# A change to a kernel

A Trainium2 kernel in Tile. Each change is traced through the code before it is run; then its result is given, and at the end why.

## The inputs

From the reference program:

~~~python
kernel_name = 'mk_sandwich_d1_jaxref_r8_fc04b2'
~~~

The reference program's inputs, by name, type and shape:

~~~text
L0_attn_hidden_states: float32 [4, 512, 256]
L0_attn_in_proj_w: float32 [1024, 256]
L0_attn_conv_w: float32 [512, 4]
L0_attn_conv_b: float32 [512]
L0_attn_x_proj_w: float32 [48, 512]
L0_attn_dt_proj_w: float32 [512, 16]
L0_attn_dt_proj_b: float32 [512]
L0_attn_A: float32 [512, 16]
L0_attn_D: float32 [512]
L0_attn_out_proj_w: float32 [256, 512]
L0_ffn_w_router: float32 [256, 16]
L0_ffn_we1: float32 [16, 256, 128]
L0_ffn_we3: float32 [16, 256, 128]
L0_ffn_we2: float32 [16, 128, 256]
L0_ffn_ws1: float32 [256, 512]
L0_ffn_ws3: float32 [256, 512]
L0_ffn_ws2: float32 [512, 256]
~~~

## The kernel

This version passes the check below. Parts that the changes do not touch are left out, as marked.

~~~python
from contextlib import ExitStack
import concourse.bass as bass
import concourse.tile as tile
from concourse import mybir
from concourse.bass import ts
from concourse.masks import make_identity
from concourse._compat import with_exitstack
F32 = mybir.dt.float32
AF = mybir.ActivationFunctionType
ALU = mybir.AluOpType
AX = mybir.AxisListType
P = 128
B, L, D = 4, 512, 256
DI = 512
NS = 16
R = 16
KC = 4
E, H, HS = 16, 128, 512
TOPK = 4
EPS = 1e-5
CD = D // P
CI = DI // P
U = 256
NU = U // P
UB = L // U
N = B * UB
SS = 4
CS = P // SS
SG = NS // SS
CG = P // CS
NJ = 2
CP = CG // NJ
CSL = SG * CP
SLOTS = CI * CSL
YS = 2 * CP
FR = 42
START = 16
CH = HS // H
EX = CH + E
EB = 2
NB = EX // EB
MS = R + 1 + 2 * NS
RINGS = dict(
    x=3, xr=2, xn=1, xn_t=3, xp=3, sig=2, xt=4, gate=2, ssm=2, dt=1, u=2, mv=6, rstd=6,
    tail=4, bt=2, ct=2, xg=2, rep=3, delta=3, h=3, dbx=3, hc=11, yg=2, o=1, xn2=1, xn_t2=2, lg=2,
    cw=2, cw_t=1, w13=3, w2=4, cwb=4, th=2, g=3, q=2, res=1, f=1, y=1, h1=1, h3=1, po=1,
)
SHIFTS = dict(
)
PATIENCE = dict(
)
GROUPS = dict(
    fA=(1, "x stats rstd norm transpose evict"),
    fB=(1, "pad0 in tail conv sigmoid silu xg0"),
    fC=(1, "x_proj ssm store_bc dt softplus inputs rep"),
    fD=(1, "gin gsig gate xg1"),
    exps=(SLOTS, "exps"),
# ... lines 58 to 76 left out
GROUP_OF = {kind: (g, per) for g, (per, kinds) in GROUPS.items() for kind in kinds.split()}
def shift_of(name):
    kind = name[0] + str(name[2]) if name[0] == "xg" else name[0]
    g, per = GROUP_OF[kind]
    n = name[1] // per
    return SHIFTS[g][n] if g in SHIFTS else 0.0, PATIENCE[g][n] if g in PATIENCE else 0.1
class Plan:
    ACROSS = {
# ... lines 85 to 90 left out
    OTHER = dict(PE=0.15, DVE=0.15, ACT=0.15, POOL=0.15, SP=0.1)
    LAND, RATE = 2.5, 250.0
    TILED, SWITCH = ("sum", "conv", "x_proj", "dt"), 0.1
    BUSY = dict(POOL=5.35, ACT=0.35, SP=6.0)
    def __init__(self, bufs):
        self.bufs, self.tasks, self.names, self.users = bufs, [], {}, {}
    def add(self, name, eng, dur, rank, fn, deps=(), alloc=(), uses=(), kb=0, done=None):
        shift, patience = shift_of(name)
        rank += shift
# ... lines 100 to 109 left out
    def order(self):
        free, landed, was_tiled = dict(self.BUSY), 0.0, False
        filled = {ring: [] for ring in self.bufs}
        waits = {}
        after = {}
# ... lines 115 to 120 left out
        def seen(d, t):
            across = self.ACROSS[d["eng"]]
            return d["done"] if d["done"] is not None else d["end"] + across.get(t["eng"], self.OTHER[d["eng"]])
        def start(t):
            at = free.get(t["eng"], 0.0)
            for d in t["deps"]:
                at = max(at, seen(d, t))
            for ring, _ in t["alloc"]:
                if len(filled[ring]) >= self.bufs[ring]:
                    for d in self.users[filled[ring][-self.bufs[ring]]]:
                        if "end" not in d:
                            return None
                        if d["eng"] != t["eng"]:
                            at = max(at, seen(d, t))
            return at
        while ready:
            first = [t for t in ready if t["done"] is not None]
            if first:
                t = first[0]
                at = 0.0
            else:
                can = [(at, t) for t in ready for at in (start(t),) if at is not None]
                soonest, t = min(can, key=lambda c: (c[0], c[1]["rank"]))
                at, t = min(
# ... lines 145 to 151 left out
            t["end"] = at + t["dur"]
            if t["eng"] == "PE":
                tiled = t["name"][0] in self.TILED
                t["end"] += self.SWITCH * (tiled != was_tiled)
                was_tiled = tiled
            if t["done"] is not None:
                t["end"] = t["done"]
            else:
                free[t["eng"]] = t["end"]
            if t["kb"] and t["done"] is None:
                landed = max(landed, t["end"]) + t["kb"] / self.RATE
                t["end"] = landed + self.LAND
            if t["done"] is None:
                out.append(t)
            for d in after.get(t["at"], ()):
                waits[d["at"]] -= 1
                if not waits[d["at"]]:
                    ready.append(d)
        left = [t["name"] for t in self.tasks if "end" not in t]
        assert not left, left[:20]
        return out
@with_exitstack
def mamba_then_moe(ctx: ExitStack, tc: tile.TileContext, a: dict, out: bass.AP):
    nc = tc.nc
    V, S, G, T = nc.vector, nc.scalar, nc.gpsimd, nc.tensor
    PSUM = bass.MemoryType.PSUM
    ctx.enter_context(tc.manual_schedule())
    const = ctx.enter_context(tc.tile_pool(name="const", bufs=1))
    stat = ctx.enter_context(tc.tile_pool(name="stat", bufs=6))
    work = ctx.enter_context(tc.tile_pool(name="work", bufs=1))
    dram = ctx.enter_context(tc.tile_pool(name="dram", bufs=N, space=bass.MemoryType.DRAM))
    ps_e = ctx.enter_context(tc.tile_pool(name="ps_e", bufs=RINGS["h"], space=PSUM))
    ps = ctx.enter_context(tc.tile_pool(name="ps", bufs=1, space=PSUM))
    x_in = a["x"].rearrange("b (h i p) d -> p (b h) i d", p=P, i=NU)
    out_v = out.rearrange("b (h i p) d -> p (b h) i d", p=P, i=NU)
    xs, xr = {}, {}
    def load_x(n, what=xs, nm="x"):
        what[n] = work.tile([P, NU, D], F32, name=nm, bufs=RINGS[nm])
        nc.sync.dma_start(out=what[n], in_=x_in[:, n])
    xs[0] = work.tile([P, NU, D], F32, name="x", bufs=3)
    nc.sync.dma_start(out=xs[0][:, 0], in_=x_in[:, 0, 0])
    nc.scalar.dma_start(out=xs[0][:, 1], in_=x_in[:, 0, 1])
    w_in = const.tile([P, CD, 2 * DI], F32, name="w_in")
    w_in_v = a["w_in"].rearrange("(k p) e -> p k e", p=P)
    nc.scalar.dma_start(out=w_in[:, :, 0:DI], in_=w_in_v[:, :, 0:DI])
    chan = const.tile([P, CI, KC + 2], F32, name="chan")
    nc.sync.dma_start(out=chan, in_=a["chan"].rearrange("(c p) k -> p c k", p=P))
    load_x(1)
    w_x = const.tile([P, CI, P // 2], F32, name="w_x")
    nc.sync.dma_start(out=w_x, in_=a["w_x"].rearrange("(c p) k -> p c k", p=P))
    one_row = const.tile([P, 1], F32, name="one_row")
    nc.sync.dma_start(out=one_row, in_=a["one_row"])
    w_dt = const.tile([P, DI], F32, name="w_dt")
    for h in range(2):
        nc.sync.dma_start(out=w_dt[h * P // 2 : h * P // 2 + R + 1, :], in_=a["w_dt"])
    a_rep = const.tile([P, CI, SG, CG], F32, name="a_rep")
    nc.sync.dma_start(out=a_rep, in_=a["a_rep"])
    nc.scalar.dma_start(out=w_in[:, :, DI:], in_=w_in_v[:, :, DI:])
    rsel = work.tile([P, CG, P], F32, name="w2", bufs=4)
    nc.sync.dma_start(out=rsel, in_=a["rsel"])
    load_x(2)
    w_out = const.tile([P, CI, D], F32, name="w_out")
    nc.sync.dma_start(out=w_out, in_=a["w_out"].rearrange("(c p) d -> p c d", p=P))
    w_r = const.tile([P, CD, E], F32, name="w_r")
    nc.sync.dma_start(out=w_r, in_=a["w_router"].rearrange("(k p) e -> p k e", p=P))
    ident = const.tile([P, P], F32, name="ident")
    make_identity(nc, ident)
    mhalf = const.tile([P, NU], F32, name="mhalf")
    G.memset(mhalf, -0.5)
    zero = const.tile([P, 1], F32, name="zero")
    G.memset(zero, 0.0)
    spare = const.tile([P, 1], F32, name="spare")
    S.activation(spare, zero, AF.Exp)
    def warm(n, bank):
        t = ps.tile([P, P], F32, name=bank)
        for _ in range(n):
            T.matmul(t, ident, ident, start=True, stop=True)
    warm(20, "f")
    sel = const.tile([P, CS], F32, name="sel")
    V.tensor_reduce(sel, ident.rearrange("p (m s) -> p m s", s=SS), AX.X, ALU.add)
    hb = const.tile([P, CI], F32, name="hb")
    V.tensor_scalar(hb, chan[:, :, KC], 0.5, None, ALU.mult)
    ident2 = const.tile([P, P // 2], F32, name="ident2")
    V.tensor_tensor(ident2, ident[:, : P // 2], ident[:, P // 2 :], ALU.add)
    taps = const.tile([P, CI, KC, P // 2], F32, name="taps")
    def make_taps():
        for c in range(CI):
            for k in range(KC):
                V.tensor_scalar_mul(taps[:, c, k, :], ident2, chan[:, c, k : k + 1])
    carry = const.tile([P, CI, SG, CG], F32, name="carry")
    conv_b = [chan[:, c, KC : KC + 1] for c in range(CI)]
    d_skip = [chan[:, c, KC + 1 : KC + 2] for c in range(CI)]
    def stats_of(t):
        st = stat.tile([P, 2, 3], F32, name="st", bufs=RINGS["mv"])
        V.bn_stats(st.rearrange("p i k -> p (i k)"), t.rearrange("p i d -> p d i"))
        return st
    def rstd_of(st, eps=EPS):
        rstd = stat.tile([P, NU], F32, name="rstd")
        off = stat.tile([P, NU], F32, name="off")
        G.tensor_scalar(rstd, st[:, :, 2], 1.0 / D, eps, ALU.mult, ALU.add)
        G.tensor_scalar(off, st[:, :, 1], -1.0, None, ALU.mult)
        G.tensor_tensor(rstd, rstd, mhalf, ALU.pow)
        G.tensor_tensor(off, off, rstd, ALU.mult)
        return off, rstd
    def normalize(dst, srcs, mr):
        for i, s in enumerate(srcs):
            S.activation(
                dst[:, i, :], s, AF.Identity, bias=mr[0][:, i : i + 1], scale=mr[1][:, i : i + 1]
            )
    def tiles_of(t):
        return [t[:, i, :] for i in range(NU)]
    plan = Plan(RINGS)
    add = plan.add
    live, q = {}, {}
    tails = {}
    for n in range(N):
        live[n] = {}
    reps, xgs, ygs, deltas, expo, dbxs, hcs, ys = {}, {}, {}, {}, {}, {}, {}, {}
    def ring(pool, shape, nm):
        return pool.tile(shape, F32, name=nm, bufs=RINGS[nm])
    def new_dram(n):
        u = live[n]
        u["xg"] = dram.tile([CI, P, 2, U], F32, name="xg")
        u["bc"] = dram.tile([2, SS, SG, U], F32, name="bc")
        u["rep"] = dram.tile([CI, P, 2, U], F32, name="rep")
    def to_xg(n, w, m, t):
        nc.sync.dma_start(out=live[n]["xg"][ts(m, 2), :, w].rearrange("j p t -> p j t"), in_=t)
    def to_rep(n, m, w, t):
        nc.sync.dma_start(out=live[n]["rep"][ts(m, 2), :, w].rearrange("j p t -> p j t"), in_=t)
    def in_parts(n, m, t):
        q["in", n, m] = t
        for j in range(2):
            for k in range(CD):
                T.matmul(
                    t[:, j, :], w_in[:, k, ts(2 * m + j, P)], q["xn_t", n][:, k, :],
                    start=k == 0, stop=k == CD - 1,
                )
                yield
    def in_proj(n, m, bank):
        for _ in in_parts(n, m, ps.tile([P, 2, U], F32, name=bank)):
            pass
    def conv(n, m, banks):
        t = q["conv", n, m] = [ps.tile([P, U], F32, name=b) for b in banks]
        q["sig", n, m] = ring(work, [P, 2, U], "sig")
        q["xt", n, m] = ring(work, [P, 2, U], "xt")
        half = [slice(r * P // 2, (r + 1) * P // 2) for r in range(2)]
        for k in range(KC):
            for j in range(2):
                for r in range(2):
                    T.matmul(
                        t[j][half[r ^ j], :], taps[half[r], 2 * m + j, k, :],
                        q["pad", n, m][half[r], j, k : k + U], start=k == 0, stop=k == KC - 1,
                    )
    def sigmoid(n, m):
        t = q["sig", n, m]
        for j in range(2):
            S.activation(
                t[:, j, :], q["conv", n, m][j], AF.Tanh,
                scale=0.5, bias=hb[:, 2 * m + j : 2 * m + j + 1],
            )
        S.activation(t, t, AF.Copy, scale=0.5, bias=0.5)
    def silu(n, m):
        t = q["xt", n, m]
        for j in range(2):
            V.scalar_tensor_tensor(
                t[:, j, :], q["conv", n, m][j], conv_b[2 * m + j], q["sig", n, m][:, j, :],
                ALU.add, ALU.mult,
            )
    def x_proj(n, bank, between=lambda c: None):
        t = q["x", n] = ps.tile([P, U // 2], F32, name=bank)
        q["ssm", n] = ring(work, [P, U // 2], "ssm")
        for c in range(CI):
            for h in range(2):
                T.matmul(
                    t[ts(h, P // 2), :], w_x[:, c, :], q["xt", n, c // 2][:, c % 2, ts(h, U // 2)],
                    start=c == 0, stop=c == CI - 1,
                )
            if c % 2:
                between(c)
    def ssm(n):
        S.activation(q["ssm", n], q["x", n], AF.Identity, bias=one_row)
    def store_bc(n):
        dst = live[n]["bc"].rearrange("w s g t -> (w s g) t")
        for h in range(2):
            src = q["ssm", n][h * P // 2 + R + 1 : h * P // 2 + MS, :]
            nc.sync.dma_start(out=dst[:, ts(h, U // 2)], in_=src)
    def dt_proj(n, banks):
        t = q["dt", n] = [ps.tile([P, CI, U // 2], F32, name=b) for b in banks]
        q["sp", n] = ring(work, [P, CI, U], "dt")
        for c in range(CI):
            for h in range(2):
                rows = slice(h * P // 2, h * P // 2 + R + 1)
                T.matmul(
                    t[h][:, c, :], w_dt[rows, ts(c, P)], q["ssm", n][rows, :], start=True, stop=True
                )
    def softplus(n):
        for h in range(2):
            S.activation(q["sp", n][:, :, ts(h, U // 2)], q["dt", n][h], AF.Softplus)
    def load_bc(n):
        for w, nm in enumerate(("bt", "ct")):
            t = live[n][nm] = ring(work, [P, SG, U], nm)
            src = live[n]["bc"][w].rearrange("s g t -> s (g t)").partition_broadcast(CS)
            nc.sync.dma_start(out=t.rearrange("p g t -> p (g t)"), in_=src)
    def load_rep(i):
        t = reps[i] = ring(work, [P, CG, 2, U], "rep")
        for g in range(CG):
            src = live[i // CI]["rep"][i % CI, ts(g, CS)].rearrange("p w t -> p (w t)")
            nc.sync.dma_start(
                out=t[:, g].rearrange("p w t -> p (w t)"),
                in_=src.unsqueeze(1).to_broadcast([CS, SS, 2 * U]),
            )
    def place(k):
        return k // SLOTS, k // CSL % CI, k // CP % SG, k % CP
    def exps(k):
        n, c, g, p = place(k)
        h = expo[k] = ps_e.tile([P, NJ, U], F32, name="h")
        dt = reps[n * CI + c]
        for j in range(NJ):
            m = NJ * p + j
            S.activation(h[:, j, :], dt[:, m, 0, :], AF.Exp, scale=a_rep[:, c, g, m : m + 1])
        for j in range(1, NJ):
            S.copy(h[:, j, 0:1], zero)
    def inputs_of(k, parts=1):
        n, c, g, _ = place(k)
        t = dbxs[k // CP] = ring(work, [P, CG, U], "dbx")
        bt = live[n]["bt"][:, g, :].unsqueeze(1).to_broadcast([P, CG, U])
        for i in range(parts):
            m = ts(i, CG // parts)
            G.tensor_tensor(t[:, m], reps[n * CI + c][:, m, 1, :], bt[:, m], ALU.mult)
        if n % UB:
            G.tensor_tensor(t[:, :, 0], t[:, :, 0], deltas[n * CI + c][:, g, :], ALU.add)
    def first():
        st = stats_of(xs[0])
        rstd = stat.tile([P, NU], F32, name="rstd")
        G.tensor_scalar(rstd, st[:, :, 2], 1.0 / D, EPS, ALU.mult, ALU.add)
        G.tensor_tensor(rstd, rstd, mhalf, ALU.pow)
        xn = ring(work, [P, NU, D], "xn")
        for i in range(NU):
            V.tensor_scalar(
                xn[:, i, :], xs[0][:, i, :], st[:, i, 1:2], rstd[:, i : i + 1],
                ALU.subtract, ALU.mult,
            )
        mr = rstd_of(stats_of(xs[1]))
        xn_t = q["xn_t", 0] = ring(work, [P, CD, U], "xn_t")
        for k, nm in enumerate(("f", "h1")):
            t = ps.tile([P, U], F32, name=nm)
            for i in range(NU):
                T.transpose(t[:, ts(i, P)], xn[:, i, ts(k, P)], ident)
            (V.tensor_copy if k else S.copy)(xn_t[:, k, :], t)
        make_taps()
        xn1 = ring(work, [P, NU, D], "o")
        normalize(xn1, tiles_of(xs[1]), mr)
        for m in range(2):
            in_proj(0, m, ("h3", "y")[m])
        for m in range(2):
            xp = q["pad", 0, m] = ring(work, [P, 2, KC - 1 + U], "xp")
            G.memset(xp[:, :, 0 : KC - 1], 0.0)
            copy = V.tensor_copy if m else S.copy
            copy(xp[:, :, KC - 1 :], q["in", 0, m])
            t = tails[1, m] = ring(stat, [P, 2, KC - 1], "tail")
            copy(t, q["in", 0, m][:, :, U - KC + 1 :])
        for m in range(2):
            conv(0, m, (("po", "f"), ("h1", "h3"))[m])
        t = ps_e.tile([P, CD, U], F32, name="h")
        for k in range(CD):
            for i in range(NU):
                T.transpose(t[:, k, ts(i, P)], xn1[:, i, ts(k, P)], ident)
        for m in range(2):
            sigmoid(0, m)
        silu(0, 0)
        q["xn_t", 1] = ring(work, [P, CD, U], "g")
        V.tensor_copy(q["xn_t", 1], t)
        silu(0, 1)
        parts = in_parts(1, 0, ps_e.tile([P, 2, U], F32, name="h"))
        for m in range(2):
            xp = q["pad", 1, m] = ring(work, [P, 2, KC - 1 + U], "xp")
            G.tensor_copy(xp[:, :, 0 : KC - 1], tails.pop((1, m)))
        def some(c):
            next(parts)
            warm(2, "f")
        S.activation(spare, zero, AF.Softplus)
        x_proj(0, "y", some)
        ssm(0)
        store_bc(0)
        rp = reps[0] = ring(work, [P, CG, 2, U], "rep")
        us = [ring(work, [P, 2, U], "u") for m in range(2)]
        dt_proj(0, ("po", "h1"))
        for _ in parts:
            pass
        softplus(0)
        V.tensor_copy(q["pad", 1, 0][:, :, KC - 1 :], q["in", 1, 0])
        dt = [q["sp", 0][:, ts(m, 2), :] for m in range(2)]
        load_bc(0)
        G.tensor_tensor(us[0][:, 0, :], dt[0][:, 0, :], q["xt", 0, 0][:, 0, :], ALU.mult)
        banks = iter("f h3 y po".split())
        spread = {}
        for h in range(2):
            for w, src in enumerate((dt[0][:, 0, :], us[0][:, 0, :])):
                t = spread[h, w] = ps.tile([P, 2, U], F32, name=next(banks))
                for j in range(2):
                    T.matmul(t[:, j, :], rsel[:, 2 * h + j, :], src, start=True, stop=True)
        for h in range(2):
            for w in range(2):
                V.tensor_copy(rp[:, ts(h, 2), w, :], spread[h, w])
        for i in range(2):
            exps(i)
        inputs_of(0, 2)
        G.tensor_tensor(us[0][:, 1, :], dt[0][:, 1, :], q["xt", 0, 0][:, 1, :], ALU.mult)
        for w, t in enumerate((dt, us)):
            nc.sync.dma_start(out=live[0]["rep"][1, :, w], in_=t[0][:, 1, :])
        load_rep(1)
        inputs_of(CP)
        G.tensor_tensor(us[1], dt[1], q["xt", 0, 1], ALU.mult)
        live[0]["dt and u"] = dt[1], us[1]
    for n in range(N):
        new_dram(n)
    first()
    def did(name, alloc=(), uses=(), eng="SP", end=0.0):
        add(name, eng, 0.0, -1.0, None, (), alloc, uses, done=end)
    did(("x", 0), [("x", ("x", 0))])
    for n in range(1, 3):
        did(("x", n), [("x", ("x", n))])
    did(("evict", 0), [("xn_t", ("xn_t", 0))], eng="ACT")
    for m in range(2):
        did(("tail", 0, m), [("tail", ("tail", 1, m))], eng="ACT")
        did(("silu", 0, m), [("xt", ("xt", 0, m))], eng="DVE")
        did(("inputs", 0, m), [("u", ("u", 0, m))], eng="POOL", end=5.35)
    did(("softplus", 0), [("dt", ("sp", 0))], eng="ACT")
    for w in range(2):
        did(("rep", 0, 0, w), (), [("sp", 0), ("u", 0, 0)], end=6.0)
        add(("rep", 0, 1, w), "SP", 0.6, 3.0 + w, lambda w=w: to_rep(0, 1, w, live[0]["dt and u"][w]),
            [("inputs", 0, 1)] if w else [], (), [("u", 0, 1) if w else ("sp", 0)], 256)
    for m in range(2):
        add(("xg", 0, 0, m), "SP", 0.9, 4.0 + m, lambda m=m: to_xg(0, 0, m, q["xt", 0, m]),
            (), (), [("xt", 0, m)], 256)
    did(("evict", 1), [("g", ("xn_t", 1))], eng="DVE")
    for m in range(2):
        did(("pad0", 1, m), [("xp", ("xp", 1, m))], [("tail", 1, m)], eng="POOL")
    did(("tail", 1, 0), (), [("xp", 1, 0)], eng="DVE")
    did(("bc", 0), [("bt", ("bt", 0)), ("ct", ("ct", 0))])
    for i in range(2):
        did(("reps", i), [("rep", ("rep", i))])
    for i in range(2):
        did(("exps", i), [("h", ("h", i))], [("rep", 0)], eng="ACT")
        did(("dbx", i), [("dbx", ("dbx", i))], [("rep", 0), ("bt", 0)], eng="POOL")
    HOME = {2: ("h1", "h3")}
    def front(n, at, over):
        banks = HOME.get(n, ("f", "h3"))
        bank = banks[0]
        count = [0]
        def rank():
            count[0] += 1
            return at + over * count[0] / 48
        def key(nm, *m):
            return (nm, n) + m
        def once(name, eng, dur, fn, deps=(), alloc=(), uses=(), kb=0):
            prev = (name[0], n - 1) + name[2:]
            deps = list(deps) + ([prev] if prev in plan.names else [])
            add(name, eng, dur, rank(), fn, deps, alloc, uses, kb)
        mine = {}
        def bank_of(m):
            return banks[m] if 0 < n < 4 else bank
        def banked(name, dur, fn, deps, uses, readers):
            once(name, "PE", dur, fn, deps, [(bank_of(name[2]), ("bank", name))], uses)
        if n > 1:
            if n > 2:
                once(key("x"), "SP", 0.5, lambda: load_x(n), (), [("x", key("x"))], (), 256)
            def stats():
                mine["mv"] = stats_of(xs[n])
            def rstd():
                mine["mr"] = rstd_of(mine["mv"])
            def norm():
                mine["xn"] = ring(work, [P, NU, D], "xn")
                normalize(mine["xn"], tiles_of(xs[n]), mine["mr"])
            def transpose():
                t = mine["t"] = ps.tile([P, CD, U], F32, name=bank)
                q["xn_t", n] = ring(work, [P, CD, U], "xn_t")
                for k in range(CD):
                    for i in range(NU):
                        T.transpose(t[:, k, ts(i, P)], mine["xn"][:, i, ts(k, P)], ident)
            def evict():
                S.copy(q["xn_t", n], mine["t"])
# ... lines 534 to 543 left out
        if n:
            def pad0(m):
                xp = q["pad", n, m] = ring(work, [P, 2, KC - 1 + U], "xp")
                if n % UB:
                    G.tensor_copy(xp[:, :, 0 : KC - 1], tails.pop((n, m)))
                else:
                    G.memset(xp[:, :, 0 : KC - 1], 0.0)
            def pad(m):
                S.copy(q["pad", n, m][:, :, KC - 1 :], q["in", n, m])
                if (n + 1) % UB:
                    t = tails[n + 1, m] = ring(stat, [P, 2, KC - 1], "tail")
                    S.copy(t, q["in", n, m][:, :, U - KC + 1 :])
# ... lines 556 to 568 left out
            for m in range(2):
                once(key("conv", m), "PE", 1.89, lambda m=m: conv(n, m, banks), [("tail", n, m)],
                     [(b, ("bank", key("conv", m), b)) for b in banks] + [("sig", key("sig", m)), ("xt", key("xt", m))],
                     [key("xp", m)])
                held = [("bank", key("conv", m), b) for b in banks]
                once(key("sigmoid", m), "ACT", 1.4, lambda m=m: sigmoid(n, m), [key("conv", m)],
                     (), held + [key("sig", m)])
                once(key("silu", m), "DVE", 0.78, lambda m=m: silu(n, m), [key("sigmoid", m)],
                     (), held + [key("sig", m), key("xt", m)])
                once(key("xg", 0, m), "SP", 0.6, lambda m=m: to_xg(n, 0, m, q["xt", n, m]),
                     [key("silu", m)], (), [key("xt", m)], 256)
            def inputs(m):
                t = mine["u", m] = ring(work, [P, 2, U], "u")
                G.tensor_tensor(t, q["sp", n][:, ts(m, 2), :], q["xt", n, m], ALU.mult)
            once(key("x_proj"), "PE", 1.02, lambda: x_proj(n, bank), [key("silu", 1), key("silu", 0)],
                 [(bank, ("bank", key("x_proj"))), ("ssm", key("ssm"))], [key("xt", 0), key("xt", 1)])
            once(key("ssm"), "ACT", 0.27, lambda: ssm(n), [key("x_proj")], (),
                 [("bank", key("x_proj")), key("ssm")])
            once(key("store_bc"), "SP", 0.4, lambda: store_bc(n), [key("ssm")], (), [key("ssm")], 32)
            held = [("bank", key("dt"), b) for b in banks]
            once(key("dt"), "PE", 1.09, lambda: dt_proj(n, banks), [key("ssm")],
                 [(b, ("bank", key("dt"), b)) for b in banks] + [("dt", key("sp"))], [key("ssm")])
            once(key("softplus"), "ACT", 3.55, lambda: softplus(n), [key("dt")], (), held + [key("sp")])
            for m in range(2):
                once(key("inputs", m), "POOL", 1.23, lambda m=m: inputs(m), [key("softplus")],
                     [("u", key("u", m))], [key("sp"), key("xt", m)])
                once(key("rep", m, 0), "SP", 0.6, lambda m=m: to_rep(n, m, 0, q["sp", n][:, ts(m, 2), :]),
                     [key("softplus")], (), [key("sp")], 256)
                once(key("rep", m, 1), "SP", 0.6, lambda m=m: to_rep(n, m, 1, mine["u", m]),
                     [key("inputs", m)], (), [key("u", m)], 256)
        def gate_in(m):
            in_proj(n, 2 + m, bank_of(m))
            mine["gsig", m] = ring(work, [P, 2, U], "sig")
            mine["gate", m] = ring(work, [P, 2, U], "gate")
        def gate_sigmoid(m):
            t = mine["gsig", m]
            S.activation(t, q["in", n, 2 + m], AF.Tanh, scale=0.5)
        def gate(m):
            V.scalar_tensor_tensor(
                mine["gate", m], mine["gsig", m], 1.0, q["in", n, 2 + m], ALU.add, ALU.mult
            )
        for m in range(2):
            once(key("gin", m), "PE", 1.73, lambda m=m: gate_in(m), [key("evict")],
                 [(bank_of(m), ("bank", key("gin", m))), ("sig", key("gsig", m)), ("gate", key("gate", m))],
                 [key("xn_t")])
            once(key("gsig", m), "ACT", 0.49, lambda m=m: gate_sigmoid(m), [key("gin", m)],
# ... lines 615 to 624 left out
    def decay0(i):
        t = deltas[i] = ring(stat, [P, SG, CG], "delta")
        dt0 = reps[i][:, :, 0, 0].unsqueeze(1).to_broadcast([P, SG, CG])
        G.tensor_tensor(t, a_rep[:, i % CI], dt0, ALU.mult)
    def decay1(i):
        S.activation(deltas[i], deltas[i], AF.Exp)
    def delta(i):
        G.tensor_tensor(deltas[i], deltas[i], carry[:, i % CI], ALU.mult)
    def scan(k):
        n, c, g, p = place(k)
        h, dbx = expo[k], dbxs[k // CP]
        flat = h.rearrange("p j t -> p (j t)")
        V.tensor_tensor_scan(
            flat, flat, dbx[:, ts(p, NJ), :].rearrange("p j t -> p (j t)"), 0.0, ALU.mult, ALU.add
        )
    def times_c(k):
        n, c, g, p = place(k)
        hc = hcs[k] = ring(work, [P, NJ, U], "hc")
        ct = live[n]["ct"][:, g, :].unsqueeze(1).to_broadcast([P, NJ, U])
        V.tensor_tensor(hc, expo[k], ct, ALU.mult)
    def keep(k):
        n, c, g, p = place(k)
        S.copy(carry[:, c, g, ts(p, NJ)], expo[k][:, :, U - 1])
    def sum_y(k0):
        for k in range(k0, k0 + YS):
            n, c, g, p = place(k)
            if k % CSL == 0:
                ys[n, c] = ps.tile([P, U], F32, name="y")
            for j in range(NJ):
                m = NJ * p + j
                T.matmul(
                    ys[n, c][m * CS : (m + 1) * CS, :], sel, hcs[k][:, j, :],
                    start=g == 0, stop=g == SG - 1,
                )
    def load_xg(i):
        xgs[i] = ring(work, [P, 2, U], "xg")
        nc.sync.dma_start(out=xgs[i], in_=live[i // CI]["xg"][i % CI])
    def close(n, c):
        xg = xgs[n * CI + c]
        V.scalar_tensor_tensor(xg[:, 0, :], xg[:, 0, :], d_skip[c], ys[n, c], ALU.mult, ALU.add)
    def gated_y(n, c):
        xg = xgs[n * CI + c]
        if c % 2 == 0:
            ygs[n, c // 2] = ring(work, [P, 2, U], "yg")
        G.tensor_tensor(ygs[n, c // 2][:, c % 2, :], xg[:, 0, :], xg[:, 1, :], ALU.mult)
    for k in range(N * SLOTS):
        n, c, g, p = place(k)
        i = n * CI + c
        if k % SLOTS == 0 and n:
            add(("bc", n), "SP", 1.2, k - 14, lambda n=n: load_bc(n), [("store_bc", n), ("bc", n - 1)],
                [("bt", ("bt", n)), ("ct", ("ct", n))], (), 1024)
        if k % CSL == 0:
            if i > 1:
# ... lines 678 to 694 left out
        if k % CP == 0 and d > 1:
            add(("dbx", d), "POOL", 2.58 if n % UB else 2.32, k - 3, lambda k=k: inputs_of(k),
                [("reps", i), ("bc", n), ("dbx", d - 1)] + ([("delta", i)] if n % UB else []),
                [("dbx", ("dbx", d))], [("rep", i), ("bt", n)] + ([("delta", i)] if n % UB else []))
        add(("scan", k), "DVE", 1.13, k, lambda k=k: scan(k), [("exps", k), ("dbx", d)], (),
            [("h", k), ("dbx", d)])
# ... lines 701 to 719 left out
    def chain(n):
        z = {}
        bank = "f" if n else "h1"
# ... lines 723 to 725 left out
        def step(nm, eng, dur, fn, deps=(), alloc=(), uses=(), kb=0):
            count[0] += 1
            prev = [(nm, n - 1)] if n else []
            add((nm, n), eng, dur, base + 0.05 * count[0], fn, list(deps) + prev, alloc, uses, kb)
        def own(nm):
            return (nm, n)
        def out_proj(h):
            if h == 0:
                z["o"] = ps.tile([P, NU, D], F32, name=bank)
            for i in range(NU):
                for c in range(2 * h, 2 * h + 2):
                    T.matmul(
                        z["o"][:, i, :], ygs[n, h][:, c % 2, ts(i, P)], w_out[:, c, :],
                        start=c == 0 and i == 0, stop=c == CI - 1, skip_group_check=True,
                    )
        def stats1():
            z["mv"] = stats_of(z["o"])
        def rstd1(eps):
            z["mr"] = rstd_of(z["mv"], eps)
        def norm1():
            z["on"] = ring(work, [P, NU, D], "o")
            normalize(z["on"], tiles_of(z["o"]), z["mr"])
        def add1():
            G.tensor_tensor(xr[n], xr[n], z["on"], ALU.add)
        def stats2():
            z["mv"] = stats_of(xr[n])
        def norm2():
            z["xn"] = ring(work, [P, NU, D], "xn2")
            normalize(z["xn"], tiles_of(xr[n]), z["mr"])
        def transpose():
            t = z["t"] = ps.tile([P, CD, U], F32, name=bank)
            r["xn_t"] = ring(work, [P, CD, U], "xn_t2")
            for k in range(CD):
                for i in range(NU):
                    T.transpose(t[:, k, ts(i, P)], z["xn"][:, i, ts(k, P)], ident)
        def evict():
            S.copy(r["xn_t"], z["t"])
        def router():
            t = z["r"] = ps.tile([P, NU, E], F32, name=bank)
            for i in range(NU):
                for k in range(CD):
                    T.matmul(
                        t[:, i, :], r["xn_t"][:, k, ts(i, P)], w_r[:, k, :],
                        start=k == 0, stop=k == CD - 1,
                    )
        def row(t):
            return t.unsqueeze(2).to_broadcast([P, NU, E])
        def pads():
            z["lg"] = ring(stat, [P, NU, E + TOPK], "lg")
            G.memset(z["lg"][:, :, E:], -1.0)
        def logits():
            z["red"] = stat.tile([P, NU], F32, name="red", bufs=2)
            V.tensor_reduce(z["red"], z["r"], AX.X, ALU.max, negate=True)
        def exp():
            for i in range(NU):
                S.activation(z["lg"][:, i, 0:E], z["r"][:, i, :], AF.Exp, bias=z["red"][:, i : i + 1])
        def choose():
            lg = z["lg"]
            top = stat.tile([P, NU, 8], F32, name="top", bufs=2)
            z["rest"] = stat.tile([P, NU, E + TOPK], F32, name="rest", bufs=2)
            for i in range(NU):
                V.max(top[:, i, :], lg[:, i, 0:E])
            V.memset(top[:, :, TOPK:], -1.0)
            for i in range(NU):
                V.match_replace(z["rest"][:, i, :], top[:, i, :], lg[:, i, :], 0.0)
        def chosen():
            z["cw"] = ring(stat, [P, NU, E], "cw")
            G.tensor_tensor(z["cw"], z["lg"][:, :, 0:E], z["rest"][:, :, 0:E], ALU.subtract)
        def total():
            z["sum"] = stat.tile([P, NU], F32, name="sum", bufs=2)
            V.tensor_reduce(z["sum"], z["cw"], AX.X, ALU.add)
            V.reciprocal(z["sum"], z["sum"])
        def share():
            G.tensor_tensor(z["cw"], z["cw"], row(z["sum"]), ALU.mult)
        def turn():
            t = z["w"] = ps.tile([P, U], F32, name=bank)
            for i in range(NU):
                T.transpose(t[0:E, ts(i, P)], z["cw"][:, i, :], ident)
        def weigh():
            z["cw_t"] = ring(work, [E, U], "cw_t")
            S.mul(z["cw_t"], z["w"][0:E, :], 0.5 * TOPK / (TOPK + 1))
        def store_cw():
            r["cw"] = dram.tile([E, U], F32, name="cwd")
            nc.sync.dma_start(out=r["cw"], in_=z["cw_t"])
        add(("xr", n), "SP", 0.5, base - 6, lambda: load_x(n, xr, "xr"),
            [("xr", n - 1)] if n else [], [("xr", own("xr"))], (), 256)
# ... lines 812 to 837 left out
    def load_w(i):
        weights[i] = ring(work, [P, EB, 2 * D], "w13")
        nc.sync.dma_start(out=weights[i], in_=a["w13"][i % NB])
    def load_w2(i):
        weights2[i] = ring(work, [P, EB, D], "w2")
        nc.sync.dma_start(out=weights2[i], in_=a["w2"][i % NB])
    def load_cw(i):
        n, m = divmod(i, NB)
        t = cws[i] = ring(work, [P, EB, U], "cwb")
        src = routed[n]["cw"][ts(m - CH // EB, EB), :].partition_broadcast(P)
        nc.sync.dma_start(out=t, in_=src)
    def hidden(i, w, nm):
        t = hid[i, w] = ps.tile([P, EB, U], F32, name=nm)
        x = routed[i // NB]["xn_t"]
        for j in range(EB):
            for k in range(CD):
                T.matmul(
                    t[:, j, :], weights[i][:, j, ts(CD * w + k, P)], x[:, k, :],
                    start=k == 0, stop=k == CD - 1,
                )
    def act(i):
        th = hid[i, "th"] = ring(work, [P, EB, U], "th")
        S.activation(th, hid[i, 0], AF.Tanh, scale=0.5)
        t = gs[i] = ring(work, [P, EB, U], "g")
        if i % NB < CH // EB:
            S.mul(t, hid[i, 0], 0.5 / (TOPK + 1))
        else:
            S.copy(t, hid[i, 0])
    def weighted(i):
        G.tensor_tensor(gs[i], gs[i], cws[i], ALU.mult)
    def gated(i):
        t = hid[i, "q"] = ring(work, [P, EB, U], "q")
        V.scalar_tensor_tensor(t, hid[i, "th"], 1.0, hid[i, 1], ALU.add, ALU.mult)
    def product(i):
        G.tensor_tensor(gs[i], gs[i], hid[i, "q"], ALU.mult)
    def down(i):
        n, m = divmod(i, NB)
        if m == 0:
            acc[n] = ps.tile([P, NU, D], F32, name="po")
        for j in range(EB):
            for t in range(NU):
                T.matmul(
                    acc[n][:, t, :], gs[i][:, j, ts(t, P)], weights2[i][:, j, :],
                    start=m == 0 and j == 0 and t == 0, stop=m == NB - 1 and j == EB - 1,
                    skip_group_check=True,
                )
    def experts(n):
        z = {}
        r = routed[n]
        for m in range(NB):
# ... lines 888 to 898 left out
            add(("act", i), "ACT", 0.96, at - 4, lambda i=i: act(i), [("h1", i)],
                [("th", ("th", i)), ("g", ("g", i))], [("h1b", i)])
            add(("h3", i), "PE", 1.73, at + 2 * third, lambda i=i: hidden(i, 1, "h3"),
                [("h1", i)] + before("h3"), [("h3", ("h3b", i))], [("xn_t2", n), ("w13", i)])
            add(("gated", i), "DVE", 0.595, at - 4, lambda i=i: gated(i), [("h3", i), ("act", i)],
                [("q", ("q", i))], [("th", i), ("h3b", i)])
            ready = [("gated", i)]
            if m >= CH // EB:
# ... lines 907 to 916 left out
        def finish():
            z["o"] = ring(work, [P, NU, D], "res")
            S.copy(z["o"], acc[n])
        def stats():
            z["mv"] = stats_of(z["o"])
        def rstd():
            z["mr"] = rstd_of(z["mv"])
        def norm():
            normalize(z["o"], tiles_of(z["o"]), z["mr"])
        def plus():
            G.tensor_tensor(z["o"], z["o"], xr[n], ALU.add)
        def store():
            nc.sync.dma_start(out=out_v[:, n], in_=z["o"])
        def last_rstd():
            st = z["mv"]
            z["rstd"] = stat.tile([P, NU], F32, name="rstd")
            G.tensor_scalar(z["rstd"], st[:, :, 2], 1.0 / D, EPS, ALU.mult, ALU.add)
            G.tensor_tensor(z["rstd"], z["rstd"], mhalf, ALU.pow)
        def last_norm():
            z["o"] = ring(work, [P, NU, D], "res")
            for i in range(NU):
                V.tensor_scalar(
                    z["o"][:, i, :], acc[n][:, i, :], z["mv"][:, i, 1:2], z["rstd"][:, i : i + 1],
                    ALU.subtract, ALU.mult,
                )
        def last_plus(i):
            G.tensor_tensor(z["o"][:, i, :], z["o"][:, i, :], xr[n][:, i, :], ALU.add)
        def last_store(i):
            (S if i else nc.sync).dma_start(out=out_v[:, n, i, :], in_=z["o"][:, i, :])
        at = SLOTS * (n + 2) + START
        if n == N - 1:
            z["o"] = None
            add(("fstats", n), "DVE", 0.6, at, lambda: z.update(mv=stats_of(acc[n])),
                [("down", n * NB + NB - 1)], [("mv", ("mv3", n))], [("po", n)])
            add(("frstd", n), "POOL", 0.95, at, last_rstd, [("fstats", n)],
                [("rstd", ("rstd3", n))], [("mv3", n)])
            add(("fnorm", n), "DVE", 0.65, at, last_norm, [("frstd", n)],
                [("res", ("res", n))], [("mv3", n), ("rstd3", n), ("po", n)])
            for i in range(NU):
                add(("fadd", n, i), "POOL", 0.62, at, lambda i=i: last_plus(i), [("fnorm", n)], (),
                    [("res", n), ("xr", n)])
                add(("fstore", n, i), "ACT" if i else "SP", 0.5, at, lambda i=i: last_store(i),
                    [("fadd", n, i)], (), [("res", n)], 128)
            return
        add(("fin", n), "ACT", 0.48, at - 4, finish, [("down", n * NB + NB - 1)], [("res", ("res", n))],
            [("po", n)])
        add(("fstats", n), "DVE", 0.61, at, stats, [("fin", n)], [("mv", ("mv3", n))], [("res", n)])
        add(("frstd", n), "POOL", 1.4, at, rstd, [("fstats", n)], [("rstd", ("rstd3", n))], [("mv3", n)])
        add(("fnorm", n), "ACT", 1.0, at, norm, [("frstd", n)], (), [("rstd3", n), ("res", n)])
        add(("fadd", n), "POOL", 1.23, at, plus, [("fnorm", n)], (), [("res", n), ("xr", n)])
        add(("fstore", n), "SP", 0.5, at, store, [("fadd", n)], (), [("res", n)], 256)
    for n in range(N):
        chain(n)
        experts(n)
    for t in plan.order():
        t["fn"]()
def kernel(**inputs):
    import numpy as np
    import concourse.bacc as bacc
    from concourse.bass_utils import run_bass_kernel_spmd
    v = {k: np.asarray(x) for k, x in inputs.items()}
    m, f = "L0_attn_", "L0_ffn_"
    order = np.arange(DI).reshape(CI, 2, P // 2)
    order[1::2] = order[1::2, ::-1]
    order = order.reshape(DI)
    w_in = v[m + "in_proj_w"]
    w_in = np.concatenate([w_in[:DI], w_in[DI:][order]])
    w_x = v[m + "x_proj_w"][:, order]
    arrays = {
        "x": v[m + "hidden_states"],
        "w_in": w_in.T,
        "w_x": np.concatenate(
            [w_x[:R], np.zeros((1, DI), np.float32)]
            + [w.reshape(SG, SS, DI).transpose(1, 0, 2).reshape(NS, DI)
               for w in (w_x[R : R + NS], w_x[R + NS :])]
            + [np.zeros((P // 2 - MS, DI), np.float32)]
        ).T,
        "one_row": np.tile(np.eye(P // 2, 1, -R, dtype=np.float32), (2, 1)),
        "w_dt": np.concatenate([v[m + "dt_proj_w"].T, v[m + "dt_proj_b"][None]])[:, order],
        "w_out": v[m + "out_proj_w"].T[order],
        "a_rep": v[m + "A"][order].reshape(CI, CG, CS, SG, SS).transpose(2, 4, 0, 3, 1).reshape(P, CI, SG, CG),
        "chan": np.concatenate(
            [
                v[m + "conv_w"],
                v[m + "conv_b"][order, None],
                v[m + "D"][order, None],
            ],
            axis=1,
        ),
    }
    p = np.arange(P)
    arrays["rsel"] = (
        np.arange(P)[:, None, None] == CS * np.arange(CG)[:, None] + p // SS
    ).astype(np.float32)
    arrays["w_router"] = v[f + "w_router"]
    def up(w, ws):
        w = np.concatenate([ws.reshape(D, CH, H).transpose(1, 0, 2), w])
        return w.reshape(EX, CD, P, H).transpose(0, 2, 1, 3).reshape(EX, P, CD * H)
    w13 = np.concatenate([up(v[f + "we1"], v[f + "ws1"]), up(v[f + "we3"], v[f + "ws3"])], axis=2)
    w2 = np.concatenate([v[f + "ws2"].reshape(CH, H, D), v[f + "we2"]])
    arrays["w13"] = w13.reshape(NB, EB, P, 2 * D).transpose(0, 2, 1, 3)
    arrays["w2"] = w2.reshape(NB, EB, P, D).transpose(0, 2, 1, 3)
    arrays = {k: np.ascontiguousarray(x) for k, x in arrays.items()}
    nc = bacc.Bacc("TRN2", target_bir_lowering=False, num_devices=1)
    aps = {
        k: nc.dram_tensor(f"in_{k}", x.shape, mybir.dt.from_np(x.dtype), kind="ExternalInput").ap()
        for k, x in arrays.items()
    }
    out = nc.dram_tensor("out_x", (B, L, D), F32, kind="ExternalOutput").ap()
    with tile.TileContext(nc) as tc:
        mamba_then_moe(tc, aps, out)
    r = run_bass_kernel_spmd(nc, [{f"in_{k}": x for k, x in arrays.items()}], core_ids=[0])
    return r.results[0]["out_x"]
~~~

## The check

Each version is built for the chip and then run in the instruction-level simulator with its race detector on. The run must end, and the outputs must be finite and agree with the reference within bounds. A version can fail by a data race, a semaphore race, a deadlock, NaN or inf, wrong values, a read of memory that it has not written, or a refusal by the build. The simulator fills memory that was never written with NaN and refuses most reads of bytes that still belong to an earlier tile. Tile gives a tile its slot at its first write; tiles of one tag take their slots in the order in which the code first writes them, while other ready work may be reordered; a deadlock over slots is found when the kernel is built. The race detector takes semaphore waits and drains, with what follows from them, as order. Queue order serves between TensorE's matmuls and transposes, except in the row-tile case below; on another engine it does not order a compute instruction's write after an earlier compute instruction's read, whatever the distance. It also counts as data races, when nothing orders them, two engines on one PSUM bank and 32-partition quadrant, reads included; two matmuls from different row tiles of one tiling mode into one bank and quadrant; and two Pool instructions in which different Q7 cores both read or both write the same 16 partitions, the cores being counted from each operand's start partition. A wait on an engine's compute instruction covers its earlier compute instructions. Most reads of SBUF or PSUM bytes last written under another tensor's name are refused, padding included.

## Change 1, to the kernel above

~~~diff
--- before.py
+++ after.py
@@ -209,6 +209,8 @@
     nc.scalar.dma_start(out=w_in[:, :, DI:], in_=w_in_v[:, :, DI:])
     rsel = work.tile([P, CG, P], F32, name="w2", bufs=4)
     nc.sync.dma_start(out=rsel, in_=a["rsel"])
+    bsel = work.tile([P, P], F32, name="q", bufs=RINGS["q"])
+    nc.sync.dma_start(out=bsel, in_=a["bsel"])
     load_x(2)
     w_out = const.tile([P, CI, D], F32, name="w_out")
     nc.sync.dma_start(out=w_out, in_=a["w_out"].rearrange("(c p) d -> p c d", p=P))
@@ -371,10 +373,10 @@
             S.activation(h[:, j, :], dt[:, m, 0, :], AF.Exp, scale=a_rep[:, c, g, m : m + 1])
         for j in range(1, NJ):
             S.copy(h[:, j, 0:1], zero)
-    def inputs_of(k, parts=1):
+    def inputs_of(k, parts=1, b=None):
         n, c, g, _ = place(k)
         t = dbxs[k // CP] = ring(work, [P, CG, U], "dbx")
-        bt = live[n]["bt"][:, g, :].unsqueeze(1).to_broadcast([P, CG, U])
+        bt = (live[n]["bt"][:, g, :] if b is None else b).unsqueeze(1).to_broadcast([P, CG, U])
         for i in range(parts):
             m = ts(i, CG // parts)
             G.tensor_tensor(t[:, m], reps[n * CI + c][:, m, 1, :], bt[:, m], ALU.mult)
@@ -416,11 +418,15 @@
         for k in range(CD):
             for i in range(NU):
                 T.transpose(t[:, k, ts(i, P)], xn1[:, i, ts(k, P)], ident)
-        for m in range(2):
-            sigmoid(0, m)
+        sigmoid(0, 0)
         silu(0, 0)
         q["xn_t", 1] = ring(work, [P, CD, U], "g")
         V.tensor_copy(q["xn_t", 1], t)
+        sig = q["sig", 0, 1]
+        for j in range(2):
+            S.activation(sig[:, j, :], q["conv", 0, 1][j], AF.Tanh, scale=0.5, bias=hb[:, 2 + j : 3 + j])
+        V.tensor_scalar(sig[:, 0, :], sig[:, 0, :], 0.5, 0.5, ALU.mult, ALU.add)
+        S.activation(sig[:, 1, :], sig[:, 1, :], AF.Copy, scale=0.5, bias=0.5)
         silu(0, 1)
         parts = in_parts(1, 0, ps_e.tile([P, 2, U], F32, name="h"))
         for m in range(2):
@@ -438,6 +444,12 @@
         dt_proj(0, ("po", "h1"))
         for _ in parts:
             pass
+        b0 = ps.tile([P, U], F32, name="f")
+        for h in range(2):
+            rows = slice(h * P // 2, h * P // 2 + MS)
+            T.matmul(b0[:, ts(h, U // 2)], bsel[rows, :], q["ssm", 0][rows, :], start=True, stop=True)
+        first_b = ring(work, [P, U], "th")
+        V.tensor_copy(first_b, b0)
         softplus(0)
         V.tensor_copy(q["pad", 1, 0][:, :, KC - 1 :], q["in", 1, 0])
         dt = [q["sp", 0][:, ts(m, 2), :] for m in range(2)]
@@ -455,7 +467,7 @@
                 V.tensor_copy(rp[:, ts(h, 2), w, :], spread[h, w])
         for i in range(2):
             exps(i)
-        inputs_of(0, 2)
+        inputs_of(0, 2, first_b)
         G.tensor_tensor(us[0][:, 1, :], dt[0][:, 1, :], q["xt", 0, 0][:, 1, :], ALU.mult)
         for w, t in enumerate((dt, us)):
             nc.sync.dma_start(out=live[0]["rep"][1, :, w], in_=t[0][:, 1, :])
@@ -1008,6 +1020,8 @@
     arrays["rsel"] = (
         np.arange(P)[:, None, None] == CS * np.arange(CG)[:, None] + p // SS
     ).astype(np.float32)
+    row = np.arange(P)[:, None] % (P // 2) - (R + 1)
+    arrays["bsel"] = ((row >= 0) & (row == SG * (p % SS))).astype(np.float32)
     arrays["w_router"] = v[f + "w_router"]
     def up(w, ws):
         w = np.concatenate([ws.reshape(D, CH, H).transpose(1, 0, 2), w])
~~~

### Trace

1. Hunks in order.
- Hunk 1: new SBUF tile `bsel` [128,128] fp32 under tag "q" (2 slots), loaded from `a["bsel"]` on the sync queue.
- Hunk 2: `inputs_of` gains `b`; when it is given, it replaces `live[n]["bt"][:, g, :]`.
- Hunk 3: `sigmoid(0, 1)` is written out by hand, with its affine part split between VectorE (j=0) and ScalarE (j=1). It touches `q["sig",0,1]` and PSUM tags "h1", "h3".
- Hunk 4: PSUM tile `b0` [128,256] under tag "f", two matmuls into it, and a copy into `first_b` [128,256] under tag "th".
- Hunk 5: `inputs_of(0, 2, first_b)`.
- Hunk 6: host array `bsel` [128,128].

2. Slot of `bsel`. Can the ring "q" jam? The other users are `gated(i)` tiles [128,2,256], 2 KiB per partition; `bsel` is 512 bytes, so the tag does not grow. `bsel` takes the first slot at its DMA. Its last readers are the two new matmuls inside `first()`, all issued before `plan.order()` runs. `gated(0)` takes the second slot and `gated(1)` reuses the first, long after the release. The DMA writes all 128 × 128 elements, and the `bufs` value 2 matches `ring`. No cycle forms here.

3. Hunk 3. `conv(0, 1, ("h1","h3"))` allocates `q["sig",0,1]` and writes two PSUM tiles. The two Tanh activations write `sig[:,0,:]` and `sig[:,1,:]` with bias `hb[:, 2:3]` and `hb[:, 3:4]`, equal to `2*m+j` for m=1. Then `(t*0.5)+0.5` runs on VectorE for j=0 and `Copy, scale=0.5, bias=0.5` on ScalarE for j=1, the same arithmetic as the removed line on each half. The halves are disjoint SBUF bytes, and both VectorE scalars are immediates. `silu(0, 1)` reads both halves through tracked tiles after both writes, and it reads the PSUM tiles only after `sig`, which depends on the ScalarE reads of those banks. First writes in tag "sig" stay in order, m=0 then m=1. This hunk keeps the values.

4. Host `bsel`. `row` is `arange(128)[:,None] % 64 - 17`, shape [128,1]; `SG * (p % SS)` is [128]; the result is [128,128]. Entry [r,p] is 1 where r % 64 = 17 + 4·(p % 4). `w_x` puts the B rows at 17..32 in `(s g)` order, so row 17 + 4s is state group g=0 of s. `load_bc` broadcasts `bc[0]` ([SS, SG·U]) 32 times, so partition p holds s = p % 4. `place(0)` gives g=0. The selection equals `bt[:, 0, :]`: for p=0 row 17, for p=3 row 29, for p=127 row 29.

5. Operands of the new matmuls. `MS = 16 + 1 + 32 = 49`. For h=0, `rows` is 0..48 and the output is `b0[:, 0:128]`; for h=1, `rows` is 64..112 and the output is `b0[:, 128:256]`. `ssm(0)` writes all 128 partitions of `q["ssm",0]` [128,128], since `x_proj` writes both 64-partition halves with `w_x[:, c, :]` 64 columns wide. No unwritten bytes are read. The time layout matches `store_bc`: half h holds tokens h·128..h·128+127. Both operands start at the same partition, 0 or 64, which the Trainium skill, page "TensorE: Matmul & The Clock Gate", gives as legal tile positions taken from the operand start. The build has no ground to refuse these shapes.

6. Do the two `start=True` flags spoil each other? The second clears the written-bits of the whole bank but not the data, and neither group accumulates further. Columns 0..127 survive, so the values would be right if the writes were ordered.

7. Are the two writes ordered? `b0` is one tile: 256 fp32 = 1024 bytes per partition, inside one 2 KiB bank. `bsel[rows, :]` has 128 columns, so each matmul writes partitions 0..127, all four quadrants of that bank. Matmul h=0 has K=49 starting at partition 0, and matmul h=1 has K=49 starting at partition 64. These are two different row tiles of the same tiling mode, rows 0..63 and rows 64..127. They stand back to back in the TensorE queue.
- The Trainium skill, page "PSUM — Partial Sum Buffer", states that different row tiles may not access one bank at the same time and that software must synchronise them. It records an error for two such writes into one bank and quadrant.
- Tile gives two TensorE instructions queue order only, and the check does not accept queue order across row tiles.
- Is there a wait between them? Both read `bsel` and `q["ssm",0]`. Both tiles are complete before h=0 may start, by a single DMA and a single activation. The release of tag "f" is also met before h=0. Any wait carried by h=1 is on an instruction that precedes h=0, so it says nothing about h=0 having finished. The two outputs are disjoint columns of one bank, and the queue order that Tile gives the two matmuls is no wait.
- The surrounding code keeps this rule explicitly. `dt_proj` writes `t[h]`, a separate bank per row half, and `conv` writes `t[j][half[r ^ j], :]`, so the two row halves land in different quadrants of a bank. The new loop has neither separation.
- Finding: an unordered pair of matmuls from different row tiles into one bank and quadrant, on every schedule.

8. Tag "f" around `b0`. The previous holder is the `warm(2, "f")` tile from `some(3)`, which has no readers and is released after its matmuls. The next holder is `spread[0,0]`, which needs `b0` released by `V.tensor_copy(first_b, b0)`. That copy depends only on the two matmuls and precedes the `rp` copies in the VectorE queue. No deadlock arises, and the PSUM bank count is unchanged.

9. `first_b`. It takes the first slot of "th" (2 slots of 2 KiB, of which it needs 1 KiB). It is written in full from PSUM by VectorE, a legal path. GpSimd reads it from SBUF in `inputs_of(0, 2, first_b)` as [128,4,256] broadcast, sliced `ts(i, 2)`, the same shape as before. It is released before `act(1)` needs the slot. `inputs_of(CP)` still reads `bt` from `load_bc(0)`, which remains in place. The bodies of `add` and `order` are partly left out; the new tiles are not registered with the plan, but their readers all lie inside `first()`.

10. Weighing. Slots, values, shapes and space close in steps 2 to 6, 8 and 9. The single fault is that of step 7, and it is certain. It is met early, in `first()`, just after the remaining `in_parts` matmuls. A small chance remains that the builder refuses the pattern or inserts a wait of its own; the printed lines show neither. The forecast is a data race reported on the bank of tag "f" between the h=0 and h=1 matmuls into `b0`.

Verdict before the run: it fails with a data race (chance of passing: 6 in 100).

### Result

The version failed with a data race.

~~~text
PsumBankConflict: PSUM bank conflict (core 0): PE WRITE(f_332) and the earlier PE WRITE(f_332) both use PSUM bank 3, partitions 0-31, and nothing orders them: the earlier instruction is PE instruction #93 and engine PE is only synchronized with PE instructions through #82. PSUM collision: two Tensor Engine matmuls from different row tiles (stationary operands at SBUF partitions 0 and 64, tiling mode 64x128) write the same PSUM bank quadrant (partitions 0-127 and 0-127) without ordering. The PE array runs different row tiles of one tiling mode concurrently; on trn2 this is NRT error 1004 (PSUM_COLLISION) at 4 or more fp32 columns per matmul and silently wrong sums at 1-2 columns.
Prior Instruction I-333 :  PE Matmult wait:S[PE_49]>=82 out=[dt.float32@f_332_set:[[256, 128], [1, 128]]] in=[dt.float32@ssm_296_set:[[128, 49], [1, 128]], dt.float32@q_95_set:[[128, 49], [1, 128]]] start_tensor_calc=True stop_tensor_calc=True tile_size=(64, 128) tile_position=(0, 0) 
Current Instruction I-334 :  PE Matmult out=[dt.float32@f_332_set+128:[[256, 128], [1, 128]]] in=[dt.float32@ssm_296_set+8192:[[128, 49], [1, 128]], dt.float32@q_95_set+8192:[[128, 49], [1, 128]]] start_tensor_calc=True stop_tensor_calc=True tile_size=(64, 128) tile_position=(64, 0)  update:S[PE_49]+=4
~~~

## Trying a fix

Step 7 of the trace found this. In the message, I-333 is its h=0 matmul (tile position (0, 0), PE #93) and I-334 its h=1 matmul ((64, 0)), both into f_332, bank 3. PE is synchronized only through #82. Each row half needs its own bank; "h3" is idle between `silu(0, 1)` and `spread`.

~~~diff
--- before.py
+++ after.py
@@ -445,10 +445,11 @@
         for _ in parts:
             pass
-        b0 = ps.tile([P, U], F32, name="f")
+        b0 = [ps.tile([P, U // 2], F32, name=b) for b in ("f", "h3")]
         for h in range(2):
             rows = slice(h * P // 2, h * P // 2 + MS)
-            T.matmul(b0[:, ts(h, U // 2)], bsel[rows, :], q["ssm", 0][rows, :], start=True, stop=True)
+            T.matmul(b0[h], bsel[rows, :], q["ssm", 0][rows, :], start=True, stop=True)
         first_b = ring(work, [P, U], "th")
-        V.tensor_copy(first_b, b0)
+        for h in range(2):
+            V.tensor_copy(first_b[:, ts(h, U // 2)], b0[h])
         softplus(0)
         V.tensor_copy(q["pad", 1, 0][:, :, KC - 1 :], q["in", 1, 0])
~~~

The halves now write separate tiles in separate banks, as in `dt_proj`, so the reported pair shares no bank. Tag "h3" was last held by `conv(0, 1)`, whose readers are issued earlier, and `spread` takes it only after the new copy. No bank is added, and `first_b` is still filled completely. The remaining risk is a second fault in the "q" or "th" slots or the split sigmoid that the race hid; it seems small. Chance of passing: 90 in 100.

The patched version passed the check.

The run confirms that with the row halves in banks "f" and "h3" the check passes; the patched version was not run on a chip. The patch cures the fault and keeps the whole change, at the price of a second bank held and two copies in place of one. "Each row half needs its own bank" is too strong: a wait between the matmuls, or operands in one row tile, would also serve. The split sigmoid was not tested alone.

## Why change 1 failed

The deciding rule is in the Trainium skill, page "PSUM — Partial Sum Buffer": two matmuls from different row tiles of one tiling mode must not write one bank and 32-partition quadrant at the same time, and software must order them. Before the change, one bank per half in `dt_proj` (`t[h]`) and `half[r ^ j]` in `conv` protected the kernel's row tiles. At 128 columns per matmul a chip would be harmed too: that page gives error 1004 from 4 columns up (not run on a chip).

The trace in hindsight. Step 7 decided it, and it holds. The result settles the doubt in step 10: the build accepted the pattern, and I-334 carries no inserted wait. Step 9 noted that `add` and `order` are partly left out without resting on them. Step 2's use of `gated` slots rests partly on left-out lines of `experts`. The patched version keeps the tags "q", "th" and "f" and hunk 3, and it passed, which agrees with steps 2, 3, 8 and 9 in the simulator.

To carry over. When a change adds matmuls whose operands start at different SBUF partitions (0 and 64 here), so that they are different row tiles of one tiling mode, check that their outputs do not share a PSUM bank and quadrant, or that a wait orders them; disjoint columns of one tile and queue order do not separate row tiles.
